# A change to a kernel

A Trainium2 kernel in raw Bass for eight cores. Each change is traced through the code before it is run; then its result is given, and at the end why.

## The inputs

The reference program's inputs, by name, type and shape, before any split over the cores:

~~~text
dense_ctx: float32 [1024, 16]
ids: int32 [1024, 39]
tbl_0: float32 [12500, 16]
tbl_1: float32 [125000, 16]
tbl_2: float32 [1250, 16]
tbl_3: float32 [1250, 16]
tbl_4: float32 [12500, 16]
tbl_5: float32 [1000, 16]
tbl_6: float32 [1250, 16]
tbl_7: float32 [12500, 16]
tbl_8: float32 [12500, 16]
tbl_9: float32 [125000, 16]
tbl_10: float32 [1250, 16]
tbl_11: float32 [12500, 16]
tbl_12: float32 [12500, 16]
tbl_13: float32 [125000, 16]
tbl_14: float32 [12500, 16]
tbl_15: float32 [1250, 16]
tbl_16: float32 [1250, 16]
tbl_17: float32 [1250, 16]
tbl_18: float32 [1000, 16]
tbl_19: float32 [1250, 16]
tbl_20: float32 [12500, 16]
tbl_21: float32 [12500, 16]
tbl_22: float32 [125000, 16]
tbl_23: float32 [125000, 16]
tbl_24: float32 [125000, 16]
tbl_25: float32 [1250, 16]
tbl_26: float32 [125000, 16]
tbl_27: float32 [125000, 16]
tbl_28: float32 [125000, 16]
tbl_29: float32 [1250, 16]
tbl_30: float32 [1250, 16]
tbl_31: float32 [1000, 16]
tbl_32: float32 [1250, 16]
tbl_33: float32 [125000, 16]
tbl_34: float32 [12500, 16]
tbl_35: float32 [1000, 16]
tbl_36: float32 [1250, 16]
tbl_37: float32 [12500, 16]
tbl_38: float32 [125000, 16]
W_top1: float32 [272, 512]
b_top1: float32 [512]
W_top2: float32 [512, 256]
b_top2: float32 [256]
W_top3: float32 [256, 1]
L0_rec_W0: float32 [1521, 128]
L0_rec_W1: float32 [4992, 128]
~~~

## The kernel

This version passes the check below. Parts that the changes do not touch are left out, as marked.

~~~python
import concourse.bass as bass
from concourse import mybir
from contextlib import ExitStack
import itertools
CORES = 8
BATCH, FIELDS, DIM, CIN = 1024 // CORES, 39, 16, 128
DENSE, HID1, HID2 = 16, 512, 256
P = 128
COLS = 512
CHUNK_B = COLS // DIM
CHUNKS = BATCH // CHUNK_B
BLOCKS = COLS // P
BLOCK_B = P // DIM
GW = FIELDS + 1
SPLIT = 3
NEAR_J = 10
NEAR_P = 125
NEAR_W = NEAR_J * DIM + 1
NEAR = 17
NEAR_PER_BANK = COLS // NEAR_W
# ... lines 21 to 23 left out
SPREAD_BANK = 3
NEAR_RUNS = [(0, 1, 3), (1, 1, 3), (2, 1, 3), (3, 2, 3), (5, 1, 2)]
SUMMED_BANKS = (1, 2)
EARLY = 27
LATE = FIELDS - EARLY
EARLY_ROWS = SPLIT * EARLY
ALL_ROWS = SPLIT * FIELDS
REPS = 6
# ... lines 32 to 53 stand in the diff
    points = list(itertools.product(range(3), repeat=3))
    at = {x: i for i, x in enumerate(points)}
    directions = [v for v in points if any(v) and next(c for c in v if c) == 1]
    quads, squared = [], set()
    for k, v in enumerate(directions):
        seen = set()
        for x in points:
            if x in seen:
# ... lines 62 to 65 left out
            quads.append((a, b, c, EARLY + k if k < LATE else a))
            if k >= LATE:
                squared.add(a)
    rest = [i for i in range(EARLY) if i not in squared]
    quads += [(a, a, b, b) for a, b in zip(rest[::2], rest[1::2])]
    quads += [(0, 0, 0, 0)] * (P - len(quads))
    pairs = [(a, b) for a in range(EARLY, FIELDS) for b in range(a, FIELDS)]
    pairs += [(EARLY, EARLY)] * (P - len(pairs))
# ... lines 74 to 88 stand in the diff
    M1, M2 = HID1 // P, HID2 // P
    ctx = ExitStack()
    with ctx:
        def sb(name, shape, dt=fp32):
            return ctx.enter_context(nc.sbuf_tensor(name, shape, dt))
        def sem(name):
            return ctx.enter_context(nc.semaphore(name))
        ids_sb = sb("ids_sb", [P, FIELDS], i32)
# ... lines 97 to 104 left out
        item = sb("item", [P, NEAR])
        item_mask = sb("item_mask", [P, NEAR, NEAR_J])
        emb = sb("emb", [P, FIELDS, DIM])
        parts = sb("parts", [P, DIM, ALL_ROWS], bf16)
        early_t = sb("early_t", [EARLY_ROWS, BATCH, DIM], bf16)
        all_t = sb("all_t", [ALL_ROWS, BATCH, DIM], bf16)
        kept = sb("kept", [P, CHUNKS, FIRST, COLS])
        masked = kept[:, 0:CHUNKS // 2, :, :].rearrange("p c r n -> p (c r n)")[:, 0:NEAR_BANKS * NEAR_PER_BANK * NEAR_J * DIM]\
# ... lines 113 to 125 stand in the diff
        gram = sb("gram", [P, GW, BATCH])
        room = gram[:, :, :].rearrange("p m b -> p (m b)")
        near_sb = room[:, 0:NEAR * NEAR_W].rearrange("p (t w) -> p t w", w=NEAR_W)
        distance = room[:, NEAR * NEAR_W:NEAR * (NEAR_W + BATCH)].rearrange("p (t b) -> p t b", b=BATCH)
        z2 = sb("z2", [P, BATCH])
        h1 = sb("h1", [P, M1, BATCH])
        h2 = sb("h2", [P, M2, BATCH])
        y_sb = sb("y_sb", [1, BATCH])
        sel_f = sb("sel_f", [ALL_ROWS, REPS * P + FIELDS])
        sel = sb("sel_b", [ALL_ROWS, REPS * P + FIELDS], bf16)
        id_f = sb("id_f", [P, P])
        id_b = sb("id_b", [P, P], bf16)
        mask = sb("mask", [P, BLOCK_B])
# ... lines 139 to 146 stand in the diff
        dense_sb = sb("dense_sb", [DENSE, BATCH])
        b1_sb = sb("b1_sb", [P, M1])
        wt2_sb = sb("wt2_sb", [P, M1, HID2])
# ... lines 150 to 168 stand in the diff
        def parts_ps(g):
            return banks[:, 6 + g, :].bitcast(bf16).rearrange("p (d b) -> p d b", b=P)
        ids_wide = banks[:, SPREAD_BANK:, :].rearrange("p k n -> p (k n)")[:, 0:NEAR * BATCH]\
            .rearrange("p (t b) -> p t b", b=BATCH)
        SUMMED = slice(SUMMED_BANKS[0] * NEAR_PER_BANK, (SUMMED_BANKS[-1] + 1) * NEAR_PER_BANK)
# ... lines 174 to 179 stand in the diff
        def h2_ps(m):
            return banks[:, (3, 6)[m], 0:BATCH]
        y_ps = banks[0:1, 7, 0:BATCH]
        ids_loaded = sem("ids_loaded")
        near_ids_loaded, near_sel_ready = sem("near_ids_loaded"), sem("near_sel_ready")
        near_ids_rounded, near_ids_split = sem("near_ids_rounded"), sem("near_ids_split")
        ids_spread = sem("ids_spread")
        near_loaded = [sem(f"near_loaded{i}") for i in range(len(NEAR_PIECES))]
        numbers_loaded, table_loaded = sem("numbers_loaded"), sem("table_loaded")
# ... lines 189 to 195 stand in the diff
        item_ready, item_mask_ready = sem("item_ready"), sem("item_mask_ready")
        masked_ready, near_done = sem("masked_ready"), sem("near_done")
        near_pe_summed = sem("near_pe_summed")
# ... lines 199 to 214 stand in the diff
        h1_summed, h2_summed = sem("h1_summed"), sem("h2_summed")
        h1_act, h1_dve, h2_act, h2_dve = sem("h1_act"), sem("h1_dve"), sem("h2_act"), sem("h2_dve")
        y_summed, y_ready = sem("y_summed"), sem("y_ready")
        def chunk_cols(parts_t, rows, c):
            return parts_t[0:rows, c * CHUNK_B:(c + 1) * CHUNK_B, :].rearrange("p b d -> p (b d)")
        def split_view(g):
            f0, f1, base, width = GROUPS[g]
            at = f0 if f0 < EARLY else f0 - EARLY
# ... lines 223 to 251 stand in the diff
            sp.dma_start(ids_sb[:, :], a["ids"]).then_inc(ids_loaded, 16)
            sp.dma_start(near_ids[:, :], a["near_ids"]).then_inc(near_ids_loaded, 16)
            sp.dma_start(numbers_sb[:, :], a["numbers"]).then_inc(numbers_loaded, 16)
            for i, (f0, f1) in enumerate(NEAR_PIECES):
                sp.dma_start(near_sb[:, f0:f1, :], a["near"][:, f0:f1, :]).then_inc(near_loaded[i], 16)
            sp.dma_start(id_f[:, :], a["ident"]).then_inc(id_loaded, 16)
            sp.dma_start(sel_f[:, :], a["sel"]).then_inc(sel_loaded, 16)
            sp.dma_start(w0a[:, :, :], a["w0a"]).then_inc(w0_loaded, 16)
# ... lines 260 to 266 stand in the diff
            sp.dma_start(dense_sb[:, :], a["dense_t"]).then_inc(top_loaded, 16)
            sp.dma_start(wt2_sb[:, :, :], a["wt2"].rearrange("(k p) n -> p k n", p=P)).then_inc(top_loaded, 16)
            sp.dma_start(b1_sb[:, :], a["b1"]).then_inc(top_loaded, 16)
            sp.dma_start(b2_sb[:, :], a["b2"]).then_inc(top_loaded, 16)
            sp.dma_start(wt3_sb[:, :], a["wt3"]).then_inc(top_loaded, 16)
            sp.wait_ge(y_ready, 1)
            sp.dma_start(out.rearrange("b a -> a b"), y_sb[:, :]).then_inc(y_stored, 16)
            sp.wait_ge(y_stored, 16)
        @block.gpsimd
        def _(pool):
            pool.wait_ge(ids_loaded, 16)
# ... lines 278 to 294 stand in the diff
                                        mask[:, None, :, None].broadcast_to([P, BLOCKS, BLOCK_B, FIELDS]),
                                        ALU.mult).then_inc(diag_ready, 1)
# ... lines 297 to 315 stand in the diff
                dst = e if step == 0 else part[2]
                nc.vector.tensor_tensor(dst, e, part[step], ALU.subtract).then_inc(rest_split, 1)
            def parts_copy(turn, piece, rows, dst):
                dve.wait_ge(parts_turned, 2 * turn + 2)
# ... lines 320 to 331 stand in the diff
                nc.vector.tensor_scalar(one_hot[:, f0:f1, :], distance[:, f0:f1, :], NEAR_J / 2, None,
                                        ALU.is_lt).then_inc(one_hot_ready, 1)
            def near_item(n):
                bank0, count, k = NEAR_RUNS[n]
                f0, f1 = bank0 * NEAR_PER_BANK, bank0 * NEAR_PER_BANK + count * k
                first_rows = banks[:, bank0:bank0 + count, 0:k * NEAR_W].rearrange(
                    "p a (t w) -> p a t w", w=NEAR_W)[:, :, :, NEAR_W - 1]
                dve.wait_ge(near_picked, bank0 + count)
                nc.vector.tensor_tensor(item[:, f0:f1].rearrange("p (a t) -> p a t", t=k),
                                        ids_near[:, f0:f1].rearrange("p (a t) -> p a t", t=k), first_rows,
                                        ALU.subtract).then_inc(item_ready, 1)
# ... lines 343 to 350 left out
            def near_mask(n, bank):
                k, b0 = NEAR_RUNS[n][2], bank * NEAR_PER_BANK
                rows = near_ps(bank, k)[:, :, 0:NEAR_J * DIM].rearrange("p t (j d) -> p t j d", d=DIM)
                dve.wait_ge(item_mask_ready, n + 1)
                nc.vector.tensor_tensor(masked[:, bank, 0:k, :, :], rows,
                                        item_mask[:, b0:b0 + k, :, None].broadcast_to([P, k, NEAR_J, DIM]),
                                        ALU.mult).then_inc(masked_ready, 1)
            def near_sum(n, bank):
                k, b0 = NEAR_RUNS[n][2], bank * NEAR_PER_BANK
                dve.wait_ge(masked_ready, bank + 1)
                nc.vector.tensor_reduce(emb[:, b0:b0 + k, :],
                                        masked[:, bank, 0:k, :, :].rearrange("p t j d -> p t d j"),
                                        AXIS.X, ALU.add).then_inc(near_done, 1)
# ... lines 364 to 371 left out
            nc.vector.tensor_tensor(near_ids_parts[32:64, :], near_ids[32:64, :], near_ids_hi[32:64, :],
                                    ALU.subtract).then_inc(near_ids_split, 1)
# ... lines 374 to 398 left out
            rest(0, 0)
            near_sum(4, 5)
            dve.wait_ge(early_gathered, 16 * (EARLY - NEAR))
            rest(1, 0)
            rest(0, 1)
            rest(2, 0)
            rest(3, 0)
            rest(1, 1)
# ... lines 407 to 452 stand in the diff
            dve.wait_ge(h2_summed, 2)
            nc.vector.tensor_scalar(h2[:, 1, :], h2_ps(1), b2_sb[:, 1:2], 0.0, ALU.add, ALU.max).then_inc(h2_dve, 1)
# ... lines 455 to 474 stand in the diff
                    act.wait_ge(rest_split, SPLIT_STEPS.index((g, 0)) + 1)
                nc.scalar.copy(part[step], e).then_inc(rounded, 1)
            def parts_copy(turn, piece, rows, dst):
                act.wait_ge(parts_turned, 2 * turn + 1)
# ... lines 479 to 490 stand in the diff
                nc.scalar.copy(emb_t[:, c0:c1, :, :], emb_t_ps(i)).then_inc(emb_t_copied, 1)
            def gram_copy(c, q):
                act.wait_ge(gram_ready, c * BLOCKS + q + 1)
                b0 = c * CHUNK_B + q * BLOCK_B
                nc.scalar.copy(gram[:, :, b0:b0 + BLOCK_B],
                               block_ps(c, q).rearrange("p (b m) -> p m b", m=GW)).then_inc(gram_copied, 1)
            act.wait_ge(warm_ready, 1)
            nc.scalar.activation(table_load[:, :], warm[0:1, 0:1], ACT.Abs).then_inc(table_loaded, 1)
            act.wait_ge(numbers_loaded, 16)
            for i, (f0, f1) in enumerate(NEAR_PIECES):
# ... lines 501 to 504 left out
            nc.scalar.copy(sel[:, :], sel_f[:, :]).then_inc(sel_ready, 1)
            act.wait_ge(id_loaded, 16)
            nc.scalar.copy(id_b[:, :], id_f[:, :]).then_inc(id_ready, 1)
            act.wait_ge(near_pe_summed, 1)
            nc.scalar.copy(emb[:, SUMMED, :], near_sum_ps).then_inc(near_copied, 1)
            act.wait_ge(near_copied, 1)
            act.wait_ge(near_done, 1)
            round_parts(0, 0)
            act.wait_ge(early_gathered, 16 * (EARLY - NEAR))
            round_parts(1, 0)
            round_parts(0, 1)
            act.wait_ge(near_done, 3)
            round_parts(2, 0)
            act.wait_ge(near_done, NEAR_BANKS - len(SUMMED_BANKS))
            round_parts(3, 0)
            round_parts(1, 1)
# ... lines 521 to 583 stand in the diff
                act.wait_ge(h1_summed, m + 1)
                nc.scalar.activation(h1[:, m, :], h1_ps(m), ACT.Relu, bias=b1_sb[:, m:m + 1]).then_inc(h1_act, 1)
            act.wait_ge(h2_summed, 1)
            nc.scalar.activation(h2[:, 0, :], h2_ps(0), ACT.Relu, bias=b2_sb[:, 0:1]).then_inc(h2_act, 1)
            act.wait_ge(y_summed, 1)
            nc.scalar.copy(y_sb[:, :], y_ps).then_inc(y_ready, 1)
        @block.tensor
        def _(pe):
            def turn_parts(turn, rows):
                for g in range(2):
# ... lines 594 to 634 stand in the diff
                    for q in range(BLOCKS):
                        mm = nc.tensor.matmul(emb_t_ps(i)[:, c - c0, q, :],
                                              chunk_cols(all_t, ALL_ROWS, c)[:, q * P:(q + 1) * P],
# ... lines 638 to 654 stand in the diff
                nc.tensor.matmul(h1_ps(m), wt1_d[:, m * P:(m + 1) * P], dense_sb[:, :], start=True, stop=False)
            def keep_warm(bank, count):
                for _ in range(count):
                    nc.tensor.matmul(banks[:, bank, :], warm[:, 0:P], warm[:, :], start=True, stop=True)
            pe.wait_ge(warm_ready, 1)
            keep_warm(0, WARM_START)
            pe.wait_ge(near_ids_split, 2)
            pe.wait_ge(near_sel_ready, 1)
# ... lines 663 to 665 left out
            keep_warm(0, WARM_SPREAD)
            for i, (f0, f1) in enumerate(NEAR_PIECES):
                pe.wait_ge(near_loaded[i], 16)
                pe.wait_ge(one_hot_ready, i + 1)
                for f in range(f0, f1):
                    bank, t = divmod(f, NEAR_PER_BANK)
                    mm = nc.tensor.matmul(banks[:, bank, t * NEAR_W:(t + 1) * NEAR_W], one_hot[:, f, :], near_sb[:, f, :],
                                          start=True, stop=True)
                    if f + 1 == NEAR or (f + 1) % NEAR_PER_BANK == 0:
                        mm.then_inc(near_picked, 1)
            pe.wait_ge(id_loaded, 16)
            pe.wait_ge(masked_ready, SUMMED_BANKS[-1] + 1)
            for j in range(NEAR_J):
# ... lines 679 to 692 stand in the diff
            replicate(0, 1)
            replicate(0, 2)
# ... lines 695 to 772 stand in the diff
                mm = nc.tensor.matmul(z2_ps, w1_sb[:, m, :], gram[:, m, :], start=(m == 0), stop=(m == FIELDS - 1))
            mm.then_inc(z2_ready, 1)
            for m in range(M1):
                nc.tensor.matmul(h1_ps(m), wt1_z[:, 0, m * P:(m + 1) * P], gram[:, FIELDS, :], start=False, stop=False)
            pe.wait_ge(z2_copied, 1)
            for m in range(M1):
                nc.tensor.matmul(h1_ps(m), wt1_z[:, 1, m * P:(m + 1) * P], z2[:, :],
                                 start=False, stop=True).then_inc(h1_summed, 1)
            for m in range(M2):
                for j in range(M1):
                    if m == 0:
                        pe.wait_ge(h1_dve if j % 2 else h1_act, j // 2 + 1)
                    mm = nc.tensor.matmul(h2_ps(m), wt2_sb[:, j, m * P:(m + 1) * P], h1[:, j, :],
                                          start=(j == 0), stop=(j == M1 - 1))
                mm.then_inc(h2_summed, 1)
            for j in range(M2):
                pe.wait_ge(h2_dve if j else h2_act, 1)
                mm = nc.tensor.matmul(y_ps, wt3_sb[:, j:j + 1], h2[:, j, :], start=(j == 0), stop=(j == M2 - 1))
            mm.then_inc(y_summed, 1)
def pair_rows(np, rows):
    none = FIELDS * FIELDS
    return_ab, return_ba = np.full((P, TILES), none), np.full((P, TILES), none)
    seen = set()
    for t, (r, s) in enumerate(PRODUCTS):
        for i in range(P):
            f, g = rows[r][i], rows[s][i]
            if (min(f, g), max(f, g)) in seen:
                continue
            seen.add((min(f, g), max(f, g)))
            return_ab[i, t] = f * FIELDS + g
            if f != g:
                return_ba[i, t] = g * FIELDS + f
    assert len(seen) == FIELDS * (FIELDS + 1) // 2
    return return_ab, return_ba
def kernel(**inputs):
# ... lines 808 to 811 left out
    sizes = [inputs[f"tbl_{f}"].shape[0] for f in range(FIELDS)]
    near_fields = [f for f in range(FIELDS) if sizes[f] <= NEAR_P * NEAR_J]
    order = near_fields + [f for f in range(FIELDS) if f not in near_fields]
# ... lines 815 to 817 left out
    for t, f in enumerate(near_fields):
# ... lines 819 to 825 left out
    rows = field_rows()
    sel = np.zeros((ALL_ROWS, REPS * P + FIELDS), np.float32)
    for part in range(SPLIT):
        for r in range(REPS):
            for i in range(P):
                sel[part_row(rows[r][i], part), r * P + i] = 1.0
        for f in range(FIELDS):
            sel[part_row(f, part), REPS * P + f] = 1.0
    block_mask = np.zeros((P, BLOCK_B), np.float32)
    for b in range(BLOCK_B):
        block_mask[b * DIM:(b + 1) * DIM, b] = 1.0
    w0 = inputs["L0_rec_W0"].reshape(FIELDS, FIELDS, CIN)[order][:, order].reshape(FIELDS * FIELDS, CIN)
    w0 = np.concatenate([w0, np.zeros((1, CIN), np.float32)])
    ab, ba = pair_rows(np, rows)
    w1 = inputs["L0_rec_W1"].reshape(FIELDS, CIN, CIN)[order]
    shared = {
# ... lines 842 to 845 left out
        "sel": sel, "ident": np.eye(P, dtype=np.float32), "block_mask": block_mask,
        "w0a": w0[ab], "w0b": w0[ba],
# ... lines 848 to 855 left out
    for core in range(CORES):
# ... lines 857 to 868 left out
~~~

## The check

Each version is built for the chip and then run in the instruction-level simulator with its race detector on. The run must end, and the outputs must be finite and agree with the reference within bounds. A version can fail by a data race, a semaphore race, a deadlock, NaN or inf, wrong values, a read of memory that it has not written, or a refusal by the build. The simulator fills memory that was never written with NaN and refuses most reads of bytes that still belong to an earlier tile.

## Change 1, to the kernel above

~~~diff
--- before.py
+++ after.py
@@ -32,22 +32,24 @@
 PRODUCTS = [(0, 1), (0, 2), (1, 2), (0, 3), (1, 3), (2, 3), (4, 5)]
 FIRST, SECOND = 3, 4
 TILES = FIRST + SECOND
-PIECES = [(c, 0, BLOCKS) for c in range(CHUNKS - 1)] + [(CHUNKS - 1, 0, BLOCKS // 2), (CHUNKS - 1, BLOCKS // 2, BLOCKS)]
 EARLY_TILES = [(c, t) for c in range(CHUNKS) for t in range(FIRST)]
 LATE_TILES = [(c, t) for c in range(CHUNKS) for t in range(FIRST, TILES)]
-TILE_ORDER = [(0, 0), (0, 1), (0, 2), (1, 0), (1, 1), (2, 0), (1, 2), (2, 1), (3, 0), (2, 2), (3, 2), (3, 1)] + LATE_TILES
-LATE_WHOLE = [(0, 5), (0, 6), (1, 6)]
-HALVED = [(2, 1), (2, 2), (3, 1), (3, 2)] + [x for x in LATE_TILES if x not in LATE_WHOLE]
-POOL_EARLY = [(2, 1), (3, 1), (3, 2)]
-POOL_PRODUCTS = POOL_EARLY + [(0, 3), (0, 6), (1, 6), (2, 6), (3, 4), (3, 6)]
-DVE_PRODUCTS = [(0, 0), (0, 1), (0, 2), (1, 0), (1, 1), (1, 2), (2, 0), (2, 2), (3, 0)] + \
-    [x for x in LATE_TILES if x not in POOL_PRODUCTS]
-WHOLE = [x for x in TILE_ORDER if x not in HALVED]
-WHOLE_SLOTS, HI_SLOTS, RAW_SLOTS = 4, 5, 7
-WARM_START, WARM_SPREAD, WARM_NEAR, WARM_TURNED = 7, 1, 14, 3
+TILE_ORDER = EARLY_TILES + LATE_TILES
+PROD_SLOTS = 16
+REP_BANK = {(0, 0): 4, (0, 1): 5, (0, 2): 3, (1, 0): 2, (1, 1): 4, (1, 2): 5, (2, 0): 6, (2, 1): 7,
+            (2, 2): 4, (3, 0): 5, (3, 1): 6, (3, 2): 7,
+            (0, 3): 4, (0, 4): 5, (0, 5): 5, (1, 3): 6, (1, 4): 5, (1, 5): 5,
+            (2, 3): 4, (2, 4): 5, (2, 5): 5, (3, 3): 6, (3, 4): 5, (3, 5): 5}
+KEPT_ORDER = [(c, r) for c in range(CHUNKS) for r in range(FIRST)] + [(c, 4) for c in range(CHUNKS)]
+REP_ORDER = [(0, 0), (0, 1), (0, 2), (1, 0), (1, 1), (1, 2), (2, 0), (2, 1), (2, 2), (3, 0), (3, 1), (3, 2)] + \
+    [(c, r) for c in range(CHUNKS) for r in range(FIRST, REPS)]
+GRAM_BANK = [[7, 0, 7, 0], [7, 1, 0, 7], [7, 2, 1, 0], [7, 3, 4, 6]]
+WARM_START, WARM_SPREAD, WARM_NEAR, WARM_TURNED = 7, 1, 7, 3
+LATE_A = 35
 GROUPS = [(0, 9, 0, EARLY), (NEAR, EARLY, 0, EARLY), (9, 15, 0, EARLY), (15, NEAR, 0, EARLY),
-          (EARLY, FIELDS, EARLY_ROWS, LATE)]
-SPLIT_STEPS = [(0, 0), (1, 0), (0, 1), (2, 0), (3, 0), (1, 1), (2, 1), (3, 1), (4, 0), (4, 1)]
+          (EARLY, LATE_A, EARLY_ROWS, LATE), (LATE_A, FIELDS, EARLY_ROWS, LATE)]
+SPLIT_STEPS = [(0, 0), (1, 0), (0, 1), (2, 0), (3, 0), (1, 1), (2, 1), (3, 1), (4, 0), (4, 1), (5, 0), (5, 1)]
+EARLY_STEPS = 8
 def part_row(field, part):
     return part * EARLY + field if field < EARLY else EARLY_ROWS + part * LATE + field - EARLY
 def field_rows():
@@ -74,15 +76,10 @@
     return [[q[r] for q in quads] for r in range(4)] + [[p[r] for p in pairs] for r in range(2)]
 def tile_done(c, t):
     return TILE_ORDER.index((c, t)) + 1
-def rep_number(c, r):
-    return c * FIRST + r if r < FIRST else (CHUNKS + c) * FIRST + r - FIRST
-REP_ORDER = sorted(((c, r) for c in range(CHUNKS) for r in range(REPS)), key=lambda x: rep_number(*x))
-DVE_KEPT = [(0, 1)]
-ACT_KEPT = [x for x in REP_ORDER if x not in DVE_KEPT]
-def product_done(c, t):
-    return (POOL_PRODUCTS if (c, t) in POOL_PRODUCTS else DVE_PRODUCTS).index((c, t)) + 1
-def halved_tile_done(h):
-    return tile_done(*HALVED[h])
+def rep_done(c, r):
+    return REP_ORDER.index((c, r)) + 1
+def gram_done(c, q):
+    return c * BLOCKS + q + 1
 def build(nc, a, tables, out):
     fp32, fp32r, bf16, i32 = mybir.dt.float32, mybir.dt.float32r, mybir.dt.bfloat16, mybir.dt.int32
     ALU, ACT, AXIS = mybir.AluOpType, mybir.ActivationFunctionType, mybir.AxisListType
@@ -113,13 +110,9 @@
             .rearrange("p (k t j d) -> p k t j d", t=NEAR_PER_BANK, j=NEAR_J, d=DIM)
         one_hot = kept[:, CHUNKS // 2:, :, :].rearrange("p c r n -> p (c r n)")[:, 0:NEAR * BATCH]\
             .rearrange("p (t b) -> p t b", b=BATCH)
-        kept_late = sb("kept_late", [P, 2, FIRST, COLS])
-        whole = sb("whole", [P, WHOLE_SLOTS, COLS])
-        raw = sb("raw", [P, RAW_SLOTS, COLS])
-        hi = sb("hi", [P, HI_SLOTS, COLS], fp32r)
-        lo = sb("lo", [P, HI_SLOTS, COLS], fp32r)
-        x1 = sb("x1", [P, 2, COLS])
-        x1_t = sb("x1_t", [P, 2, BLOCKS, CIN])
+        kept_late = sb("kept_late", [P, CHUNKS, COLS])
+        prod = sb("prod", [P, PROD_SLOTS, COLS])
+        x1_t = sb("x1_t", [P, CHUNKS, BLOCKS, CIN])
         emb_t = sb("emb_t", [P, CHUNKS, BLOCKS, FIELDS])
         emb_diag = sb("emb_diag", [P, CHUNKS, BLOCKS, BLOCK_B, GW])
         warm = sb("warm", [P, COLS], bf16)
@@ -139,8 +132,6 @@
         w0a = sb("w0a_sb", [P, TILES, CIN])
         w0b = sb("w0b_sb", [P, TILES, CIN])
         w0 = sb("w0", [P, TILES, CIN])
-        w0_hi = sb("w0_hi", [P, TILES, CIN], fp32r)
-        w0_lo = sb("w0_lo", [P, TILES, CIN], fp32r)
         w1_sb = sb("w1_sb", [P, FIELDS, CIN])
         wt1_z = sb("wt1_z", [P, 2, HID1])
         wt1_d = sb("wt1_d", [DENSE, HID1])
@@ -150,19 +141,16 @@
         b2_sb = sb("b2_sb", [P, M2])
         wt3_sb = sb("wt3_sb", [P, M2])
         banks = ctx.enter_context(nc.psum_tensor("banks", [P, 8, COLS], fp32))
-        def x1_ps(c):
-            return banks[:, c, :]
-        def rep_ps(n):
-            return banks[:, 4 + n % 2, :]
-        def x1_t_ps(i):
-            _, q0, q1 = PIECES[i]
-            return banks[:, 6 if i < CHUNKS else 4, 0:(q1 - q0) * CIN].rearrange("p (q o) -> p q o", o=CIN)
+        def x1_t_ps(c, q):
+            return banks[:, c, q * CIN:(q + 1) * CIN]
+        def rep_ps(c, r):
+            return banks[:, REP_BANK[c, r], :]
         EMB_T_CHUNKS = [(0, 3), (3, 4)]
         def emb_t_ps(i):
             c0, c1 = EMB_T_CHUNKS[i]
             return banks[:, 6 + i, 0:(c1 - c0) * BLOCKS * FIELDS].rearrange("p (c q m) -> p c q m", q=BLOCKS, m=FIELDS)
         def block_ps(c, q):
-            return banks[:, c if q % 2 else 7, 0:BLOCK_B * GW]
+            return banks[:, GRAM_BANK[c][q], 0:BLOCK_B * GW]
         HALF_D = DIM // 2
         COPIED = [[slice(0, CHUNK_B), slice(CHUNK_B, 2 * CHUNK_B), slice(2 * CHUNK_B, BATCH)],
                   [slice(0, CHUNK_B), slice(CHUNK_B, BATCH)]]
@@ -174,6 +162,9 @@
         near_sum_ps = banks[:, 6, 0:len(SUMMED_BANKS) * NEAR_PER_BANK * DIM].rearrange("p (t d) -> p t d", d=DIM)
         def near_ps(bank, k):
             return banks[:, bank, 0:k * NEAR_W].rearrange("p (t w) -> p t w", w=NEAR_W)
+        w0b_ps = [banks[:, 0, 0:COLS], banks[:, 1, 0:TILES * CIN - COLS]]
+        w0_flat, w0a_flat, w0b_flat = (x[:, :, :].rearrange("p t o -> p (t o)") for x in (w0, w0a, w0b))
+        W0_PIECES = [(0, COLS), (COLS, TILES * CIN)]
         z2_ps = banks[:, 4, 0:BATCH]
         def h1_ps(m):
             return banks[:, (0, 1, 2, 5)[m], 0:BATCH]
@@ -189,7 +180,8 @@
         sel_loaded, id_loaded, mask_loaded = sem("sel_loaded"), sem("id_loaded"), sem("mask_loaded")
         w0_loaded, w1_loaded, top_loaded = sem("w0_loaded"), sem("w1_loaded"), sem("top_loaded")
         y_stored = sem("y_stored")
-        early_gathered, late_gathered = sem("early_gathered"), sem("late_gathered")
+        early_gathered = sem("early_gathered")
+        late_gathered = [sem(f"late_gathered{i}") for i in range(2)]
         ids_near_ready, warm_ready = sem("ids_near_ready"), sem("warm_ready")
         distance_ready, one_hot_ready = sem("distance_ready"), sem("one_hot_ready")
         near_picked = sem("near_picked")
@@ -199,16 +191,13 @@
         near_copied = sem("near_copied")
         rounded, rest_split = sem("rounded"), sem("rest_split")
         sel_ready, id_ready, diag_ones = sem("sel_ready"), sem("id_ready"), sem("diag_ones")
-        w0_summed, w0_hi_ready, w0_lo_ready = sem("w0_summed"), sem("w0_hi_ready"), sem("w0_lo_ready")
+        w0b_passed, w0_summed = sem("w0b_passed"), sem("w0_summed")
         parts_turned = sem("parts_turned")
         parts_t_ready = [sem(f"parts_t_ready{i}") for i in range(2)]
         parts_t_act_ready = [sem(f"parts_t_act_ready{i}") for i in range(2)]
         rep_ready = sem("rep_ready")
-        kept_ready, kept_dve_ready = sem("kept_ready"), sem("kept_dve_ready")
-        prod_ready, pool_prod_ready = sem("prod_ready"), sem("pool_prod_ready")
-        hi_ready, lo_ready = sem("hi_ready"), sem("lo_ready")
-        tile_added = sem("tile_added")
-        x1_copied, x1_turned, x1_t_copied = sem("x1_copied"), sem("x1_turned"), sem("x1_t_copied")
+        kept_ready, prod_ready = sem("kept_ready"), sem("prod_ready")
+        tile_added, x1_t_copied = sem("tile_added"), sem("x1_t_copied")
         emb_turned, emb_t_copied, diag_ready = sem("emb_turned"), sem("emb_t_copied"), sem("diag_ready")
         gram_ready, gram_copied = sem("gram_ready"), sem("gram_copied")
         z2_ready, z2_copied = sem("z2_ready"), sem("z2_copied")
@@ -223,29 +212,13 @@
             part = [parts[:, :, base + s * width + at:base + s * width + at + f1 - f0] for s in range(SPLIT)]
             return emb[:, f0:f1, :].rearrange("p f d -> p d f"), part
         def kept_rep(c, r):
-            return kept[:, c, r, :] if r < FIRST else kept_late[:, c % 2, r - FIRST, :]
+            return kept[:, c, r, :] if r < FIRST else kept_late[:, c, :]
+        def prod_of(c, t):
+            return prod[:, TILE_ORDER.index((c, t)) % PROD_SLOTS, :]
         def wait_kept(engine, c, r):
-            if (c, r) in DVE_KEPT:
-                engine.wait_ge(kept_dve_ready, DVE_KEPT.index((c, r)) + 1)
-            else:
-                engine.wait_ge(kept_ready, ACT_KEPT.index((c, r)) + 1)
-        def product(engine, ops, c, t, done):
-            r, s = PRODUCTS[t]
-            wait_kept(engine, c, r)
-            wait_kept(engine, c, s)
-            if (c, t) in WHOLE:
-                n = WHOLE.index((c, t))
-                if n >= WHOLE_SLOTS:
-                    engine.wait_ge(tile_added, tile_done(*WHOLE[n - WHOLE_SLOTS]))
-                dst = whole[:, n % WHOLE_SLOTS, :]
-            else:
-                h = HALVED.index((c, t))
-                if h >= RAW_SLOTS:
-                    engine.wait_ge(lo_ready, h - RAW_SLOTS + 1)
-                dst = raw[:, h % RAW_SLOTS, :]
-            ops.tensor_tensor(dst, kept_rep(c, r), kept_rep(c, s), ALU.mult).then_inc(done, 1)
+            engine.wait_ge(kept_ready, KEPT_ORDER.index((c, r)) + 1)
         def wait_product(engine, c, t):
-            engine.wait_ge(pool_prod_ready if (c, t) in POOL_PRODUCTS else prod_ready, product_done(c, t))
+            engine.wait_ge(prod_ready, tile_done(c, t))
         block = ctx.enter_context(nc.Block())
         @block.sync
         def _(sp):
@@ -260,7 +233,8 @@
             sp.dma_start(w0b[:, :, :], a["w0b"]).then_inc(w0_loaded, 16)
             sp.dma_start(mask[:, :], a["block_mask"]).then_inc(mask_loaded, 16)
             sp.wait_ge(early_gathered, 16 * (EARLY - NEAR))
-            sp.wait_ge(late_gathered, 16 * LATE)
+            sp.wait_ge(late_gathered[0], 16 * (LATE_A - EARLY))
+            sp.wait_ge(late_gathered[1], 16 * (FIELDS - LATE_A))
             sp.dma_start(w1_sb[:, :, :], a["w1"]).then_inc(w1_loaded, 16)
             sp.dma_start(wt1_z[:, :, :], a["wt1"][0:2 * P, :].rearrange("(k p) n -> p k n", p=P)).then_inc(top_loaded, 16)
             sp.dma_start(wt1_d[:, :], a["wt1"][2 * P:2 * P + DENSE, :]).then_inc(top_loaded, 16)
@@ -278,17 +252,12 @@
             for f in range(NEAR, FIELDS):
                 pool.indirect_dma_start(emb[:, f, :], None, tables[f - NEAR],
                                         bass.IndirectOffsetOnAxis(ap=ids_sb[:, f:f + 1], axis=0)
-                                        ).then_inc(early_gathered if f < EARLY else late_gathered, 16)
+                                        ).then_inc(early_gathered if f < EARLY else late_gathered[0 if f < LATE_A else 1], 16)
             pool.wait_ge(mask_loaded, 16)
             for c in range(CHUNKS):
                 nc.gpsimd.tensor_copy(emb_diag[:, c, :, :, FIELDS],
                                       mask[:, None, :].broadcast_to([P, BLOCKS, BLOCK_B])).then_inc(diag_ones, 1)
-            for c, t in POOL_EARLY:
-                product(pool, nc.gpsimd, c, t, pool_prod_ready)
             for c in range(CHUNKS):
-                for t in range(FIRST, TILES):
-                    if (c, t) in POOL_PRODUCTS:
-                        product(pool, nc.gpsimd, c, t, pool_prod_ready)
                 pool.wait_ge(emb_t_copied, 1 if c < EMB_T_CHUNKS[0][1] else 2)
                 nc.gpsimd.tensor_tensor(emb_diag[:, c, :, :, 0:FIELDS],
                                         emb_t[:, c, :, None, :].broadcast_to([P, BLOCKS, BLOCK_B, FIELDS]),
@@ -297,19 +266,16 @@
         @block.vector
         def _(dve):
             def multiply(c, t):
-                if (c, t) in DVE_PRODUCTS:
-                    product(dve, nc.vector, c, t, prod_ready)
-            def keep(c, r):
-                n = rep_number(c, r)
-                dve.wait_ge(rep_ready, n + 1)
-                nc.vector.tensor_copy(kept_rep(c, r), rep_ps(n)).then_inc(kept_dve_ready, 1)
-            def low_part(c, t):
-                if (c, t) in WHOLE:
-                    return
-                h = HALVED.index((c, t))
-                dve.wait_ge(hi_ready, h + 1)
-                nc.vector.tensor_tensor(lo[:, h % HI_SLOTS, :], raw[:, h % RAW_SLOTS, :],
-                                        hi[:, h % HI_SLOTS, :].bitcast(fp32), ALU.subtract).then_inc(lo_ready, 1)
+                r, s = PRODUCTS[t]
+                n = TILE_ORDER.index((c, t))
+                wait_kept(dve, c, r)
+                if (c, s) in KEPT_ORDER:
+                    wait_kept(dve, c, s)
+                else:
+                    dve.wait_ge(rep_ready, rep_done(c, s))
+                if n >= PROD_SLOTS:
+                    dve.wait_ge(tile_added, n - PROD_SLOTS + 1)
+                nc.vector.tensor_tensor(prod_of(c, t), kept_rep(c, r), rep_ps(c, s), ALU.mult).then_inc(prod_ready, 1)
             def rest(g, step):
                 e, part = split_view(g)
                 dve.wait_ge(rounded, SPLIT_STEPS.index((g, step)) + 1)
@@ -320,12 +286,6 @@
                 b = COPIED[turn][piece]
                 nc.vector.tensor_copy(dst[:, b, HALF_D:DIM],
                                       parts_ps(1)[0:rows, :, b].rearrange("p d b -> p b d")).then_inc(parts_t_ready[turn], 1)
-            def x1_t_copy(i):
-                c, q0, q1 = PIECES[i]
-                dve.wait_ge(x1_turned, i + 1)
-                if c >= 2:
-                    dve.wait_ge(gram_ready, (c - 1) * BLOCKS)
-                nc.vector.tensor_copy(x1_t[:, c % 2, q0:q1, :], x1_t_ps(i)).then_inc(x1_t_copied, 1)
             def near_hot(i):
                 f0, f1 = NEAR_PIECES[i]
                 dve.wait_ge(distance_ready, i + 1)
@@ -407,46 +367,32 @@
             rest(2, 1)
             rest(3, 1)
             dve.wait_ge(w0_loaded, 32)
-            nc.vector.tensor_tensor(w0[:, :, :], w0a[:, :, :], w0b[:, :, :], ALU.add).then_inc(w0_summed, 1)
+            for i, (k0, k1) in enumerate(W0_PIECES):
+                dve.wait_ge(w0b_passed, i + 1)
+                nc.vector.tensor_tensor(w0_flat[:, k0:k1], w0a_flat[:, k0:k1], w0b_ps[i], ALU.add).then_inc(w0_summed, 1)
             parts_copy(0, 0, EARLY_ROWS, early_t)
-            keep(0, 1)
             parts_copy(0, 1, EARLY_ROWS, early_t)
             multiply(0, 0)
             parts_copy(0, 2, EARLY_ROWS, early_t)
             multiply(0, 1)
             multiply(0, 2)
-            multiply(1, 0)
-            multiply(1, 1)
-            multiply(1, 2)
-            dve.wait_ge(w0_hi_ready, 1)
-            nc.vector.tensor_tensor(w0_lo[:, :, :], w0[:, :, :], w0_hi[:, :, :].bitcast(fp32),
-                                    ALU.subtract).then_inc(w0_lo_ready, 1)
-            multiply(2, 0)
-            multiply(2, 2)
-            dve.wait_ge(late_gathered, 16 * LATE)
+            for c in range(1, CHUNKS - 1):
+                for t in range(FIRST):
+                    multiply(c, t)
+            dve.wait_ge(late_gathered[0], 16 * (LATE_A - EARLY))
             rest(4, 0)
+            multiply(3, 0)
             rest(4, 1)
-            multiply(3, 0)
-            low_part(2, 1)
+            multiply(3, 1)
+            multiply(3, 2)
+            dve.wait_ge(late_gathered[1], 16 * (FIELDS - LATE_A))
+            rest(5, 0)
+            rest(5, 1)
             parts_copy(1, 0, ALL_ROWS, all_t)
             parts_copy(1, 1, ALL_ROWS, all_t)
-            low_part(2, 2)
-            low_part(3, 1)
-            low_part(3, 2)
             for c in range(CHUNKS):
-                if c:
-                    low_part(c - 1, 6)
-                multiply(c, 3)
-                if c >= 2:
-                    x1_t_copy(c - 2)
-                multiply(c, 4)
-                multiply(c, 5)
-                low_part(c, 3)
-                low_part(c, 4)
-                low_part(c, 5)
-            low_part(CHUNKS - 1, 6)
-            for i in range(CHUNKS - 2, len(PIECES)):
-                x1_t_copy(i)
+                for t in range(FIRST, TILES):
+                    multiply(c, t)
             for m in range(1, M1, 2):
                 dve.wait_ge(h1_summed, m + 1)
                 nc.vector.tensor_scalar(h1[:, m, :], h1_ps(m), b1_sb[:, m:m + 1], 0.0, ALU.add, ALU.max).then_inc(h1_dve, 1)
@@ -455,20 +401,8 @@
         @block.scalar
         def _(act):
             def keep(c, r):
-                n = rep_number(c, r)
-                act.wait_ge(rep_ready, n + 1)
-                if r >= FIRST and c >= 2:
-                    for products in POOL_PRODUCTS, DVE_PRODUCTS:
-                        wait_product(act, *[x for x in products if x[0] == c - 2 and x[1] >= FIRST][-1])
-                nc.scalar.copy(kept_rep(c, r), rep_ps(n)).then_inc(kept_ready, 1)
-            def high_part(c, t):
-                if (c, t) in WHOLE:
-                    return
-                h = HALVED.index((c, t))
-                wait_product(act, c, t)
-                if h >= HI_SLOTS:
-                    act.wait_ge(tile_added, halved_tile_done(h - HI_SLOTS))
-                nc.scalar.copy(hi[:, h % HI_SLOTS, :], raw[:, h % RAW_SLOTS, :]).then_inc(hi_ready, 1)
+                act.wait_ge(rep_ready, rep_done(c, r))
+                nc.scalar.copy(kept_rep(c, r), rep_ps(c, r)).then_inc(kept_ready, 1)
             def round_parts(g, step):
                 e, part = split_view(g)
                 if step:
@@ -479,12 +413,9 @@
                 b = COPIED[turn][piece]
                 nc.scalar.copy(dst[:, b, 0:HALF_D],
                                parts_ps(0)[0:rows, :, b].rearrange("p d b -> p b d")).then_inc(parts_t_act_ready[turn], 1)
-            def x1_copy(i):
-                c, q0, q1 = PIECES[i]
+            def x1_t_copy(c):
                 act.wait_ge(tile_added, tile_done(c, TILES - 1))
-                if c >= 2:
-                    act.wait_ge(x1_turned, c - 1)
-                nc.scalar.copy(x1[:, c % 2, q0 * P:q1 * P], x1_ps(c)[:, q0 * P:q1 * P]).then_inc(x1_copied, 1)
+                nc.scalar.copy(x1_t[:, c, :, :].rearrange("p q o -> p (q o)"), banks[:, c, :]).then_inc(x1_t_copied, 1)
             def emb_t_copy(i):
                 c0, c1 = EMB_T_CHUNKS[i]
                 act.wait_ge(emb_turned, i + 1)
@@ -521,63 +452,43 @@
             round_parts(2, 1)
             round_parts(3, 1)
             parts_copy(0, 0, EARLY_ROWS, early_t)
-            act.wait_ge(w0_summed, 1)
-            nc.scalar.copy(w0_hi[:, :, :], w0[:, :, :]).then_inc(w0_hi_ready, 1)
             keep(0, 0)
+            keep(0, 1)
             parts_copy(0, 1, EARLY_ROWS, early_t)
+            keep(0, 2)
             parts_copy(0, 2, EARLY_ROWS, early_t)
-            keep(0, 2)
-            keep(1, 0)
-            keep(1, 1)
-            keep(1, 2)
-            keep(2, 0)
-            keep(2, 1)
-            keep(2, 2)
+            for c in range(1, CHUNKS - 1):
+                for r in range(FIRST):
+                    keep(c, r)
+            act.wait_ge(late_gathered[0], 16 * (LATE_A - EARLY))
+            round_parts(4, 0)
             keep(3, 0)
-            act.wait_ge(late_gathered, 16 * LATE)
-            round_parts(4, 0)
             keep(3, 1)
             round_parts(4, 1)
             keep(3, 2)
-            high_part(2, 1)
-            high_part(2, 2)
+            act.wait_ge(late_gathered[1], 16 * (FIELDS - LATE_A))
+            round_parts(5, 0)
+            round_parts(5, 1)
             parts_copy(1, 0, ALL_ROWS, all_t)
             parts_copy(1, 1, ALL_ROWS, all_t)
-            high_part(3, 1)
-            keep(0, 3)
-            high_part(3, 2)
             keep(0, 4)
             emb_t_copy(0)
             emb_t_copy(1)
-            high_part(0, 3)
-            keep(0, 5)
-            high_part(0, 4)
-            high_part(0, 5)
-            high_part(0, 6)
-            for c in range(CHUNKS - 1):
-                keep(c + 1, 3)
-                keep(c + 1, 4)
-                high_part(c + 1, 3)
-                keep(c + 1, 5)
-                high_part(c + 1, 4)
-                if c:
-                    gram_copy(c - 1, 0)
-                high_part(c + 1, 5)
-                if c:
-                    gram_copy(c - 1, 1)
-                x1_copy(c)
-                high_part(c + 1, 6)
-                if c:
-                    gram_copy(c - 1, 2)
-                    gram_copy(c - 1, 3)
-            gram_copy(CHUNKS - 2, 0)
-            gram_copy(CHUNKS - 2, 1)
-            x1_copy(CHUNKS - 1)
-            x1_copy(CHUNKS)
-            gram_copy(CHUNKS - 2, 2)
-            gram_copy(CHUNKS - 2, 3)
+            keep(1, 4)
+            x1_t_copy(0)
+            keep(2, 4)
             for q in range(BLOCKS):
-                gram_copy(CHUNKS - 1, q)
+                gram_copy(0, q)
+            x1_t_copy(1)
+            keep(3, 4)
+            for q in range(BLOCKS):
+                gram_copy(1, q)
+            x1_t_copy(2)
+            x1_t_copy(3)
+            for q in range(BLOCKS):
+                gram_copy(2, q)
+            for q in range(BLOCKS):
+                gram_copy(3, q)
             act.wait_ge(z2_ready, 1)
             nc.scalar.copy(z2[:, :], z2_ps).then_inc(z2_copied, 1)
             for m in range(0, M1, 2):
@@ -594,41 +505,29 @@
                     for d in range(HALF_D):
                         mm = nc.tensor.transpose(parts_ps(g)[0:rows, d, :], parts[:, g * HALF_D + d, 0:rows], id_b[:, :])
                     mm.then_inc(parts_turned, 1)
+            def rep_consumed(c, r):
+                if (c, r) in KEPT_ORDER:
+                    wait_kept(pe, c, r)
+                last = [t for t in range(TILES) if PRODUCTS[t][1] == r]
+                if last:
+                    wait_product(pe, c, last[-1])
             def replicate(c, r):
-                n = rep_number(c, r)
-                if n >= 2:
-                    wait_kept(pe, *REP_ORDER[n - 2])
+                earlier = [x for x in REP_ORDER[:REP_ORDER.index((c, r))] if REP_BANK[x] == REP_BANK[c, r]]
+                if earlier:
+                    rep_consumed(*earlier[-1])
                 src, rows = (early_t, EARLY_ROWS) if r < FIRST else (all_t, ALL_ROWS)
-                nc.tensor.matmul(rep_ps(n), sel[0:rows, r * P:(r + 1) * P], chunk_cols(src, rows, c),
+                nc.tensor.matmul(rep_ps(c, r), sel[0:rows, r * P:(r + 1) * P], chunk_cols(src, rows, c),
                                  start=True, stop=True).then_inc(rep_ready, 1)
             def add_tile(c, t):
-                start, stop = t == 0, t == TILES - 1
-                if (c, t) in WHOLE:
-                    pe.wait_ge(w0_summed, 1)
-                    wait_product(pe, c, t)
-                    mm = nc.tensor.matmul(x1_ps(c), w0[:, t, :], whole[:, WHOLE.index((c, t)) % WHOLE_SLOTS, :],
-                                          start=start, stop=stop)
-                else:
-                    h = HALVED.index((c, t))
-                    pe.wait_ge(w0_lo_ready, 1)
-                    pe.wait_ge(hi_ready, h + 1)
-                    nc.tensor.matmul(x1_ps(c), w0_lo[:, t, :], hi[:, h % HI_SLOTS, :], start=start, stop=False)
-                    nc.tensor.matmul(x1_ps(c), w0_hi[:, t, :], hi[:, h % HI_SLOTS, :], start=False, stop=False)
-                    pe.wait_ge(lo_ready, h + 1)
-                    mm = nc.tensor.matmul(x1_ps(c), w0_hi[:, t, :], lo[:, h % HI_SLOTS, :], start=False, stop=stop)
+                pe.wait_ge(w0_summed, len(W0_PIECES))
+                wait_product(pe, c, t)
+                if t == 0:
+                    for x in [x for x in REP_ORDER if REP_BANK[x] == c]:
+                        rep_consumed(*x)
+                for q in range(BLOCKS):
+                    mm = nc.tensor.matmul(x1_t_ps(c, q), prod_of(c, t)[:, q * P:(q + 1) * P], w0[:, t, :],
+                                          start=(t == 0 and q == 0), stop=(t == TILES - 1 and q == BLOCKS - 1))
                 mm.then_inc(tile_added, 1)
-            def turn_x1(i):
-                c, q0, q1 = PIECES[i]
-                pe.wait_ge(x1_copied, i + 1)
-                if i == 0:
-                    pe.wait_ge(emb_t_copied, 1)
-                elif i < CHUNKS:
-                    pe.wait_ge(x1_t_copied, i)
-                else:
-                    wait_kept(pe, CHUNKS - 1, REPS - 2)
-                for q in range(q0, q1):
-                    mm = nc.tensor.transpose(x1_t_ps(i)[:, q - q0, :], x1[:, c % 2, q * P:(q + 1) * P], id_f[:, :])
-                mm.then_inc(x1_turned, 1)
             def turn_emb(i):
                 c0, c1 = EMB_T_CHUNKS[i]
                 for c in range(c0, c1):
@@ -638,17 +537,17 @@
                                               sel[:, REPS * P:REPS * P + FIELDS], start=True, stop=True)
                 mm.then_inc(emb_turned, 1)
             def gram_block(c, q):
-                for i, (piece_c, q0, _) in enumerate(PIECES):
-                    if (piece_c, q0) == (c, q):
-                        pe.wait_ge(x1_t_copied, i + 1)
+                pe.wait_ge(x1_t_copied, c + 1)
                 pe.wait_ge(diag_ready, c + 1)
-                if q == 0 and c == 0:
+                before = [(k, b) for k in range(CHUNKS) for b in range(BLOCKS)
+                          if (k, b) < (c, q) and GRAM_BANK[k][b] == GRAM_BANK[c][q]]
+                if before:
+                    pe.wait_ge(gram_copied, gram_done(*before[-1]))
+                elif GRAM_BANK[c][q] == 7:
                     pe.wait_ge(emb_t_copied, 2)
-                elif q == 0:
-                    pe.wait_ge(gram_copied, c * BLOCKS - 1)
-                elif q >= 2:
-                    pe.wait_ge(gram_copied, c * BLOCKS + q - 1)
-                nc.tensor.matmul(block_ps(c, q), x1_t[:, c % 2, q, :],
+                elif GRAM_BANK[c][q] >= 4:
+                    wait_product(pe, CHUNKS - 1, TILES - 1)
+                nc.tensor.matmul(block_ps(c, q), x1_t[:, c, q, :],
                                  emb_diag[:, c, q, :, :].rearrange("p b m -> p (b m)"),
                                  start=True, stop=True).then_inc(gram_ready, 1)
             def dense_part(m):
@@ -679,14 +578,15 @@
                 mm = nc.tensor.matmul(near_sum_ps, id_f[:, :], masked[:, SUMMED_BANKS[0]:SUMMED_BANKS[-1] + 1, :, j, :]
                                       .rearrange("p k t d -> p (k t) d"), start=(j == 0), stop=(j == NEAR_J - 1))
             mm.then_inc(near_pe_summed, 1)
+            pe.wait_ge(w0_loaded, 32)
+            for i, (k0, k1) in enumerate(W0_PIECES):
+                nc.tensor.matmul(w0b_ps[i], id_f[:, :], w0b_flat[:, k0:k1], start=True, stop=True).then_inc(w0b_passed, 1)
             keep_warm(7, WARM_NEAR)
             pe.wait_ge(id_ready, 1)
-            pe.wait_ge(rest_split, len(SPLIT_STEPS) - 2)
+            pe.wait_ge(rest_split, EARLY_STEPS)
             turn_parts(0, EARLY_ROWS)
             pe.wait_ge(sel_ready, 1)
-            keep_warm(0, WARM_TURNED)
-            pe.wait_ge(parts_t_ready[0], 1)
-            pe.wait_ge(parts_t_act_ready[0], 1)
+            keep_warm(2, WARM_TURNED)
             pe.wait_ge(parts_t_ready[0], 1)
             pe.wait_ge(parts_t_act_ready[0], 1)
             replicate(0, 0)
@@ -695,78 +595,61 @@
             pe.wait_ge(parts_t_ready[0], 2)
             pe.wait_ge(parts_t_act_ready[0], 2)
             replicate(1, 0)
+            replicate(1, 1)
             add_tile(0, 0)
-            replicate(1, 1)
             replicate(1, 2)
             add_tile(0, 1)
             pe.wait_ge(parts_t_ready[0], 3)
             pe.wait_ge(parts_t_act_ready[0], 3)
             replicate(2, 0)
+            replicate(2, 1)
             add_tile(0, 2)
-            replicate(2, 1)
             add_tile(1, 0)
             replicate(2, 2)
+            add_tile(1, 1)
+            add_tile(1, 2)
             replicate(3, 0)
-            add_tile(1, 1)
             replicate(3, 1)
+            add_tile(2, 0)
             replicate(3, 2)
-            add_tile(2, 0)
-            add_tile(1, 2)
+            add_tile(2, 1)
+            add_tile(2, 2)
             pe.wait_ge(rest_split, len(SPLIT_STEPS))
+            wait_product(pe, 3, 2)
             turn_parts(1, ALL_ROWS)
-            add_tile(2, 1)
-            pe.wait_ge(parts_t_ready[1], 1)
-            pe.wait_ge(parts_t_act_ready[1], 1)
+            add_tile(3, 0)
+            add_tile(3, 1)
+            add_tile(3, 2)
+            pe.wait_ge(parts_t_ready[1], 2)
+            pe.wait_ge(parts_t_act_ready[1], 2)
             replicate(0, 3)
             replicate(0, 4)
-            add_tile(3, 0)
-            pe.wait_ge(parts_t_ready[1], 2)
-            pe.wait_ge(parts_t_act_ready[1], 2)
             turn_emb(0)
             turn_emb(1)
             replicate(0, 5)
-            add_tile(2, 2)
-            add_tile(3, 2)
-            add_tile(3, 1)
             pe.wait_ge(diag_ones, CHUNKS)
-            for c in range(CHUNKS - 1):
-                replicate(c + 1, 3)
-                replicate(c + 1, 4)
+            for c in range(CHUNKS):
+                if c + 1 < CHUNKS:
+                    if c == 0:
+                        pe.wait_ge(emb_t_copied, 1)
+                    replicate(c + 1, 3)
                 add_tile(c, 3)
+                add_tile(c, 4)
+                if c + 1 < CHUNKS:
+                    replicate(c + 1, 4)
+                add_tile(c, 5)
+                add_tile(c, 6)
+                if c + 1 < CHUNKS:
+                    replicate(c + 1, 5)
                 if c:
-                    turn_x1(c - 1)
-                add_tile(c, 4)
-                replicate(c + 1, 5)
-                add_tile(c, 5)
-                if c:
-                    gram_block(c - 1, 0)
-                    gram_block(c - 1, 1)
-                add_tile(c, 6)
-                if c:
-                    gram_block(c - 1, 2)
-                    gram_block(c - 1, 3)
-            add_tile(CHUNKS - 1, 3)
-            turn_x1(CHUNKS - 2)
-            add_tile(CHUNKS - 1, 4)
-            add_tile(CHUNKS - 1, 5)
-            gram_block(CHUNKS - 2, 0)
-            gram_block(CHUNKS - 2, 1)
-            add_tile(CHUNKS - 1, 6)
-            gram_block(CHUNKS - 2, 2)
-            turn_x1(CHUNKS - 1)
-            gram_block(CHUNKS - 2, 3)
-            turn_x1(CHUNKS)
-            gram_block(CHUNKS - 1, 0)
-            gram_block(CHUNKS - 1, 1)
+                    for q in range(BLOCKS):
+                        gram_block(c - 1, q)
+            for q in range(BLOCKS):
+                gram_block(CHUNKS - 1, q)
             pe.wait_ge(top_loaded, 7 * 16)
-            pe.wait_ge(gram_copied, (CHUNKS - 1) * BLOCKS)
-            wait_kept(pe, CHUNKS - 1, REPS - 1)
-            dense_part(0)
-            gram_block(CHUNKS - 1, 2)
-            gram_block(CHUNKS - 1, 3)
-            dense_part(1)
-            dense_part(2)
-            dense_part(3)
+            pe.wait_ge(gram_copied, gram_done(CHUNKS - 2, BLOCKS - 1))
+            for m in range(M1):
+                dense_part(m)
             pe.wait_ge(gram_copied, CHUNKS * BLOCKS)
             pe.wait_ge(w1_loaded, 16)
             for m in range(FIELDS):
~~~

### Trace

1. Hunks in order.
- Constants: `TILE_ORDER` becomes early then late tiles. `PROD_SLOTS = 16`, `REP_BANK`, `KEPT_ORDER`, `REP_ORDER` and `GRAM_BANK` are new. The late group splits at `LATE_A = 35`, and `SPLIT_STEPS` grows to 12.
- Helpers: `rep_done` and `gram_done`.
- SBUF: `whole/raw/hi/lo/x1/w0_hi/w0_lo` go. `prod`, a one-row `kept_late` and a four-chunk `x1_t` come.
- PSUM: x1 is accumulated already transposed in banks 0..3, and `w0b_ps` sits in banks 0 and 1.
- Semaphores: `late_gathered` becomes two, `w0b_passed` is new, and the halving and x1 semaphores go.
- Pool makes no products. DVE multiplies SBUF by PSUM. ACT keeps and copies x1_t. PE gets a new order.

2. Space. Removed bytes per partition: 12288 + 8192 + 14336 + 20480 + 4096 + 4096 + 7168 = 70656. Added: 8192 (`kept_late`) + 32768 (`prod`) + 8192 (`x1_t`) = 49152. The total shrinks.

3. Are counts and issue orders aligned?
- ACT keeps (0,0..2), (1,·), (2,·), (3,0..2), then (0,4), (1,4), (2,4), (3,4). This is `KEPT_ORDER`.
- PE replicates the twelve early ones, then (0,3), (0,4), (0,5), (1,3), (1,4), (1,5) and so on. This is `REP_ORDER`.
- DVE multiplies and PE adds both follow `TILE_ORDER`.
- Slots: tile n=16, (1,3), waits `tile_added` 1, which is tile 0 out of slot 0. n=27 waits 12, the tile with index 11, slot 11. Both match.

4. Late split. Group 4 has `at`=0 and width 8; group 5 has `at`=8 and width 4. With base 81 and stride 12 they tile columns 81..116. Gathers 27..34 give 8·16 on the first semaphore and 35..38 give 4·16 on the second. Each wait asks for the whole sum, so no partial DMA count can meet it. Steps run (4,0), (4,1), (5,0), (5,1) on both engines; `rest_split` reaches 12.

5. w0 sum. `w0b_ps[0]` overwrites near bank 0 and `w0b_ps[1]` near bank 1. Has DVE finished reading them? PE passed `pe.wait_ge(masked_ready, SUMMED_BANKS[-1] + 1)`, a count of 3, covering banks 0, 1 and 2. The mask schedule itself is partly left out, but `near_sum` fixes the count as bank+1. The pieces are 512 and 384 fp32 columns, one bank each. DVE takes w0a from SBUF and one PSUM input, which is legal. `add_tile` waits `w0_summed` 2 before clearing bank 0. The warm-up moved to bank 2, so it does not hit the banks DVE reads.

6. New accumulation: `start=(t == 0 and q == 0)`, with four column groups in one bank. Is q=1 at t=0 adding to stale data? The Trainium skill's page "PSUM — Partial Sum Buffer" says `first_mm` clears the bits of the whole 2 KiB bank over the written quadrants, and that later groups on disjoint columns then overwrite. Here all 128 partitions are written and the columns are disjoint, so q=1..3 overwrite at t=0 and add from t=1. Does another start fall in bank c between t=0 and t=6? Banks 0 and 1 have no replicate. Bank 2 has (1,0) and bank 3 has (0,2), both issued before their t=0, with `rep_consumed` waited. Gram blocks enter bank c only after `x1_t_copied` c+1. The sum is intact.

7. Operands. `prod[:, q*128..]` is stationary, [128,128] fp32, and `w0[:, t, :]` moves. The result is [column, CIN], which is the transposed layout `gram_block` uses as stationary. The copy is [P,512] to [P,512].

8. Early replicate banks.
- (1,1) in bank 4 waits kept (0,0).
- (1,2) in bank 5 waits kept (0,1) and product (0,0).
- (2,0) in bank 6 and (2,1) in bank 7 land where `parts_ps` lived; PE has waited both copy counts at 3.
- (2,2) in bank 4 waits product (1,0).
- (3,0) in bank 5 waits product (1,2).
- (3,1) waits kept (2,0), and (3,2) waits product (2,0).
- Near banks 3..5: `rest_split` 8 needs ACT's `near_done` wait of 4, so all masks were made.

Can ACT and DVE read one bank together? `multiply` waits the keep of s when s is kept, so DVE follows ACT.

9. `turn_parts(1)` rewrites banks 6 and 7, holding (3,1) and (3,2). `wait_product(pe, 3, 2)` is count 12, which includes product (3,0), and each product followed its keep. Both banks are free.

10. Late banks.
- (0,3) in bank 4 waits product (2,2).
- (0,4) in bank 5 waits kept (3,0), and (0,5) waits kept (0,4).
- (1,3) in bank 6 follows `emb_t_copied` 1.
- (1,4) waits product (0,6), and (1,5) waits kept (1,4).
- (2,3) waits product (0,5), and (3,3) waits product (1,5).
- (3,4) waits product (2,6), and (3,5) waits kept (3,4).

11. Cycles?
- First trip: DVE `multiply(0,0)` needs kept (0,1), which ACT does before its `parts_copy(0, 1)`. PE's replicates 0..2 need only the first piece.
- Split: ACT `round(4,0)`, DVE `rest(4,0)`, ACT keeps (3,0) and (3,1), DVE `multiply(3,0)`, ACT `round(4,1)`. Each waits backwards.
- Loop c=1: (2,5) needs kept (2,4). ACT reaches it after `x1_t_copy(0)`, which needs `tile_added` 16, done in c=0. `gram_block(0,·)` and `gram_copy(0,·)` then alternate.
- c=2: (3,5) needs kept (3,4), after `gram_copy(0,·)` and `x1_t_copy(1)` at 20. Both are already issued.
- c=3: `add_tile(3,6)` precedes the grams of chunk 2, so `x1_t_copy(3)` at 28 does not hold up `gram_copy(2,·)`.

No cycle appears.

12. Gram banks.
- Chunk 0, banks 7,0,7,0: waits are emb_t 2, x1_t, copied 1, copied 2.
- Chunk 1, banks 7,1,0,7: copied 3, x1_t, copied 4, copied 5.
- Chunk 2, banks 7,2,1,0: copied 8, x1_t, copied 6, copied 7.
- Chunk 3, banks 7,3,4,6: copied 9, x1_t, then product (3,6), which ends the reads of (2,3) in bank 4 and (3,3) in bank 6.

13. Tail. `dense_part` writes banks 0, 1, 2 and 5. `gram_copied` 12 frees the first three. Bank 5 held (3,5), read by product (3,6), which PE waited in gram (3,2). z2 in bank 4, h2 in banks 3 and 6 and y in bank 7 follow `gram_copied` 16.

14. Aliases. `masked` and `one_hot` lie in `kept`. The first keep follows `rep_ready`, which PE raises after `rest_split` 8 and after its own near sums and picks. `kept_late` is written only for r=4 and read only by tile 6.

15. Weighing: no fault was found. The riskiest new access is the four-group accumulation in one bank; `start=(t == 0 and q == 0)` closes it. Next is bank 5, shared by reps 4 and 5 and then by h1; `rep_consumed` and the product wait close that. The forecast is that it passes.

Verdict before the run: it passes the check (chance of passing: 93 in 100).

### Result

The version passed the check. It also gave the right result on a Trainium2 chip.

## Why change 1 passed

A near version failed with a data race:

~~~text
PsumBankConflict: PSUM bank conflict (core 0): PE WRITE(banks) and the earlier Activation READ(banks) both use PSUM bank 2, partitions 0-31, and nothing orders them: the earlier instruction is Activation instruction #56 and engine PE is only synchronized with Activation instructions through #55.
Prior Instruction I-478 : ACT TensorCopy wait:S[gram_ready]>=10 out=[dt.float32@gram_set+72:[[5120, 128], [128, 40], [1, 8]]] in=[dt.float32@banks_set+1024:[[4096, 128], [1, 40], [40, 8]]]  update:S[gram_copied]++1
[cut]
~~~

From that version to this one:

~~~diff
--- before.py
+++ after.py
@@ -522,4 +522,7 @@
                 pe.wait_ge(w0_summed, len(W0_PIECES))
                 wait_product(pe, c, t)
+                if t == 0:
+                    for x in [x for x in REP_ORDER if REP_BANK[x] == c]:
+                        rep_consumed(*x)
                 for q in range(BLOCKS):
                     mm = nc.tensor.matmul(x1_t_ps(c, q), prod_of(c, t)[:, q * P:(q + 1) * P], w0[:, t, :],
@@ -645,4 +648,5 @@
                 gram_block(CHUNKS - 1, q)
             pe.wait_ge(top_loaded, 7 * 16)
+            pe.wait_ge(gram_copied, gram_done(CHUNKS - 2, BLOCKS - 1))
             for m in range(M1):
                 dense_part(m)
~~~

The place most easily broken is the hand-over of banks 0, 1 and 2 from the gram blocks to `dense_part`. `GRAM_BANK[2] = [7, 2, 1, 0]` puts chunk 2's blocks 1, 2 and 3 there, and `h1_ps(m)` uses `(0, 1, 2, 5)[m]`. Each copy must end before PE writes that bank. `pe.wait_ge(gram_copied, gram_done(CHUNKS - 2, BLOCKS - 1))` waits for 2·4+3+1 = 12, which covers copies 10, 11 and 12. The old kernel waited for the same 12 with `(CHUNKS - 1) * BLOCKS`.

The near version lacked this line. I-478 waits `gram_ready` >= 10, reads at 1024 = 2·512 (bank 2) and writes gram at 72 = 2·32+8: it is `gram_copy(2, 1)`. PE's last wait on `gram_copied` was then 9, for bank 7 in `gram_block(3, 0)`; `gram_block(3, 1)` adds none, and for their banks `(3, 2)` and `(3, 3)` wait only on a product. That fits "only synchronized with Activation instructions through #55". The PE write is likely `dense_part(2)`; the message does not name it. By the code, banks 1 and 0 lacked the order too (copies 11 and 12).

The deciding rule, in the message, is that uses of one bank and quadrant by two engines must be ordered; the Trainium skill's PSUM page says that two engines must not use one bank and quadrant at the same time.

The trace in hindsight. The forecast was right. Step 13 decided it: "`gram_copied` 12 frees the first three" is exactly the order the near version lacked, and step 12's list of waits, ending in 9 for chunk 3, recounts correctly. One detail is false and harmless: step 1 calls `REP_ORDER` new, but the old kernel already had that list, built with `sorted`, in the same order. Step 15 ranked the one-bank accumulation and bank 5 as the riskiest places and passed over this wait, although step 13 had closed it. Step 5 leaned on a mask schedule that is partly left out, and step 8's `near_done` count of 4 on `NEAR_BANKS`, whose definition is left out. The passing runs, on the simulator and on the chip, fit both readings.

To carry over. When PSUM banks are reassigned, list for each bank the last reader on another engine and check that the next writer's engine has waited for that reader's own count or for a count that covers it, not merely for an earlier count of the same semaphore.
